# A change to a kernel

A Trainium2 kernel in Tile for eight cores. Each change is traced through the code before it is run; then its result is given, and at the end why.

## The reference

~~~python
import numpy as np
import jax
import jax.numpy as jnp
def _softmax(x, axis=-1):
    return jax.nn.softmax(x, axis=axis)
def _gelu(x):
    return jax.nn.gelu(x, approximate=True)
def _silu(x):
    return jax.nn.silu(x)
def _sigmoid(x):
    return jax.nn.sigmoid(x)
def _layernorm(x, axis=-1, eps=1e-05):
    m = jnp.mean(x, axis=axis, keepdims=True)
    v = jnp.var(x, axis=axis, keepdims=True)
    return (x - m) / jnp.sqrt(v + eps)
def _scatter_add(tgt, idx, src, axis=0):
    return tgt.at[idx].add(src)
def _segment_sum(src, seg, n):
    return jax.ops.segment_sum(src, seg, n)
kernel_name = 'mk_adaln_ffn_d1_seqx_r4_bf0c65'
def setup_float32(seed: int=0):
    np.random.seed(seed)
    _w = jnp.asarray
    def _rec_inputs():
        import jax
        import jax.numpy as jnp
        _rk = jax.random.key(0)
        x = -0.000125 + 0.9999 * jax.random.normal(jax.random.fold_in(_rk, 1), (32, 64, 1024), jnp.float32)
        _lenS = 64 - jax.random.randint(jax.random.fold_in(_rk, 7), (32,), 0, max(1, 64 // 4) + 1, jnp.int32)
        _lenS2 = 64 - jax.random.randint(jax.random.fold_in(_rk, 8), (32,), 0, max(1, 64 // 4) + 1, jnp.int32)
        cond_128 = 0.0061147 + 1.02565 * jax.random.normal(jax.random.fold_in(_rk, 11), (32, 128), jnp.float32)
        fside_S_0 = -0.022604 + 0.987366 * jax.random.normal(jax.random.fold_in(_rk, 12), (64,), jnp.float32)
        return (x, cond_128, fside_S_0)
    x, cond_128, fside_S_0 = _rec_inputs()
    def _L0_cond_setup():
        import jax, jax.numpy as jnp
        import numpy as np
        from jax import lax
        N, C_IN, L = (32, 64, 1024)
        C_OUT, K, GROUPS = (64, 9, 4)
        C_DIM, PAD, STRIDE = (128, 4, 1)
        key = jax.random.key(0)
        k1, k2, k3, k4, k5 = jax.random.split(key, 5)
        x = jax.random.normal(k1, (N, C_IN, L), dtype=jnp.float32)
        c = jax.random.normal(k2, (N, C_DIM), dtype=jnp.float32)
        weight = jax.random.normal(k3, (C_OUT, C_IN // GROUPS, K), dtype=jnp.float32)
        c_weight = jax.random.normal(k4, (C_OUT, C_DIM), dtype=jnp.float32)
        bias = jax.random.normal(k5, (C_OUT,), dtype=jnp.float32)
        return {'x': x, 'c': c, 'weight': weight, 'c_weight': c_weight, 'bias': bias}
    _L0_cond_all = _L0_cond_setup()
    _L0_cond_in = {k: v for k, v in _L0_cond_all.items() if k in ('weight', 'c_weight')}
    del _L0_cond_all
    def _L0_ffn_setup():
        import jax, jax.numpy as jnp
        import numpy as np
        IN_F = 1024
        OUT_F = 1024
        RANK = 8
        NUM_EXPERTS = 64
        TOP_K = 16
        ROUTER_DIM = 16
        ALPHA = 32
        SCALING = ALPHA / TOP_K
        BOTTLENECK = NUM_EXPERTS * RANK
        key = jax.random.key(0)
        ks = jax.random.split(key, 5)
        x = jax.random.normal(ks[0], (4, 1024, IN_F), dtype=jnp.float32)
        bound_a = float(np.sqrt(6.0 / IN_F))
        A_w = jax.random.uniform(ks[1], (BOTTLENECK, IN_F), jnp.float32, -bound_a, bound_a)
        B_w = jax.random.normal(ks[2], (OUT_F, BOTTLENECK), dtype=jnp.float32) * 0.02
        Wq_w = jax.random.normal(ks[3], (ROUTER_DIM, IN_F), dtype=jnp.float32) * 0.02
        keys = jax.random.normal(ks[4], (NUM_EXPERTS, ROUTER_DIM), dtype=jnp.float32) * 0.01
        return {'x': x, 'A_w': A_w, 'B_w': B_w, 'Wq_w': Wq_w, 'keys': keys}
    _L0_ffn_all = _L0_ffn_setup()
    _L0_ffn_in = {k: v for k, v in _L0_ffn_all.items() if k in ('A_w', 'B_w', 'Wq_w', 'keys')}
    del _L0_ffn_all
    return {'x': x, 'cond_128': cond_128, 'fside_S_0': fside_S_0, 'L0_cond_weight': _L0_cond_in['weight'], 'L0_cond_c_weight': _L0_cond_in['c_weight'], 'L0_ffn_A_w': _L0_ffn_in['A_w'], 'L0_ffn_B_w': _L0_ffn_in['B_w'], 'L0_ffn_Wq_w': _L0_ffn_in['Wq_w'], 'L0_ffn_keys': _L0_ffn_in['keys']}
def reference_float32(x, cond_128, fside_S_0, L0_cond_weight, L0_cond_c_weight, L0_ffn_A_w, L0_ffn_B_w, L0_ffn_Wq_w, L0_ffn_keys):
    import jax
    import jax.numpy as jnp
    def _L0_cond_ref(x, c, weight, c_weight, bias):
        import jax, jax.numpy as jnp
        import numpy as np
        from jax import lax
        N, C_IN, L = (32, 64, 1024)
        C_OUT, K, GROUPS = (64, 9, 4)
        C_DIM, PAD, STRIDE = (128, 4, 1)
        out = lax.conv_general_dilated(x, weight, window_strides=(STRIDE,), padding=[(PAD, PAD)], dimension_numbers=('NCH', 'OIH', 'NCH'), feature_group_count=GROUPS)
        ctx = jnp.einsum('nd,od->no', c, c_weight)
        out = out + ctx[:, :, None] + bias[None, :, None]
        return out
    def _L0_ffn_ref(x, A_w, B_w, Wq_w, keys):
        import jax, jax.numpy as jnp
        import numpy as np
        IN_F = 1024
        OUT_F = 1024
        RANK = 8
        NUM_EXPERTS = 64
        TOP_K = 16
        ROUTER_DIM = 16
        ALPHA = 32
        SCALING = ALPHA / TOP_K
        BOTTLENECK = NUM_EXPERTS * RANK
        q = jnp.einsum('bsd,rd->bsr', x, Wq_w)
        scores = jnp.einsum('bsr,er->bse', q, keys)
        top_vals, top_idx = jax.lax.top_k(scores, TOP_K)
        top_w = jax.nn.softmax(top_vals, axis=-1)
        gate = jnp.sum(jax.nn.one_hot(top_idx, NUM_EXPERTS, dtype=top_w.dtype) * top_w[..., None], axis=-2)
        z = jnp.einsum('bsd,nd->bsn', x, A_w)
        z = z.reshape(*z.shape[:-1], NUM_EXPERTS, RANK)
        z_gated = (z * gate[..., None]).reshape(*z.shape[:-2], BOTTLENECK)
        out = jnp.einsum('bsn,on->bso', z_gated, B_w) * SCALING
        return out
    x = x + _L0_ffn_ref(_L0_cond_ref(x, cond_128, L0_cond_weight, L0_cond_c_weight, fside_S_0), L0_ffn_A_w, L0_ffn_B_w, L0_ffn_Wq_w, L0_ffn_keys)
    return x
_drawn_inputs = setup_float32
def setup_float32(seed=0):
    import zlib
    import numpy as np
    out = dict(_drawn_inputs(seed))
    spreads = {}
    factors = {}
    for name, (base, spread) in spreads.items():
        noise = np.random.default_rng([zlib.crc32(name.encode()), seed]).standard_normal(out[name].shape)
        drawn = base * np.exp(spread * noise) if base else spread * noise
        out[name] = jnp.asarray(drawn.astype(out[name].dtype))
    for name, factor in factors.items():
        out[name] = (out[name] * factor).astype(out[name].dtype)
    return out
def setup_inputs():
    return {k: jnp.asarray(v).astype(jnp.bfloat16) for k, v in setup_float32(0).items()}
def reference(**inputs):
    out = reference_float32(**{k: v.astype(jnp.float32) for k, v in inputs.items()})
    return jax.tree.map(lambda v: v.astype(jnp.bfloat16), out)
~~~

## The kernel

This version passes the check below.

~~~python
import concourse.bass as bass
import concourse.tile as tile
from concourse import mybir
from concourse.libnrt import PhysicalAddress, logical_to_physical_core_id
from concourse.kernels.custom_comms.operand import get_peer_info
from concourse.masks import make_identity
BF = mybir.dt.bfloat16
F16 = mybir.dt.float16
F32 = mybir.dt.float32
I32 = mybir.dt.int32
ALU = mybir.AluOpType
ACTF = mybir.ActivationFunctionType
ET = mybir.EngineType
R = 8
NB = 4
L = 1024
HS = 2.0 ** -6
MS = 2.0 ** 8
XW = L + 8
NP = 4
N_WARM = 5
def input_shard_spec():
    ranks = ("core_a", "core_b", "hbm")
    return {"x": (ranks, None, None), "cond_128": (ranks, None)}
def kernel(tc, ins, outs):
    nc = tc.nc
    x, cond, bias = ins["x"], ins["cond_128"], ins["fside_S_0"]
    cw, ccw = ins["L0_cond_weight"], ins["L0_cond_c_weight"]
    A, B = ins["L0_ffn_A_w"], ins["L0_ffn_B_w"]
    Wq, keys = ins["L0_ffn_Wq_w"], ins["L0_ffn_keys"]
    out = outs[0]
    with (
        tc.sbuf_pool(name="consts", bufs=1) as cp,
        tc.sbuf_pool(name="work", bufs=2) as wp,
        tc.psum_pool(name="ps", bufs=1) as pp,
        tc.manual_schedule(engines={ET.PE, ET.SP, ET.Activation, ET.DVE}),
    ):
        xc = [cp.tile([128, 2, XW], BF, name=f"xc{i}") for i in range(2)]
        w_sb = cp.tile([64, 144], BF, name="w_sb")
        a_d = [cp.tile([128, 4, 256], BF, name=f"a_d{r}") for r in range(2)]
        Ad = A[:, :].rearrange("(a i r) (k f) -> k r i a f", i=32, r=4, k=4)
        a_sb = cp.tile([128, 2, 1024], BF, name="a_sb")
        Av = A[:, :].rearrange("(p rr) d -> p rr d", rr=4)
        nc.sync.dma_start(w_sb[:], cw[:, :, :].rearrange("o c k -> o (c k)"))
        for xt in xc:
            nc.vector.memset(xt[:, :, 0:4], 0.0)
            nc.vector.memset(xt[:, :, L + 3:XW], 0.0)
        ones = cp.tile([1, 128], BF, name="ones")
        nc.vector.memset(ones[:], 1.0)
        dummy = cp.tile([128, 512], BF, name="dummy")
        nc.vector.memset(dummy[:], 0.0)
        tiny = cp.tile([1, 1], F32, name="tiny")
        nc.scalar.activation(tiny[:], ones[:, 0:1], ACTF.Exp)
        xv = x[:, :, :].rearrange("n c l -> c n l")
        def load_x(n0, t):
            nc.sync.dma_start(xc[n0 // 2][t:128:2, :, 4 - t:4 - t + L], xv[:, n0:n0 + 2, :])
        b_sb = cp.tile([1, 64], BF, name="b_sb")
        cc_sb = cp.tile([68, 128], BF, name="cc_sb")
        keys_sb = cp.tile([64, 16], BF, name="keys_sb")
        wq_sb = cp.tile([16, 1024], BF, name="wq_sb")
        bw_sb = cp.tile([128, 8, 512], BF, name="bw_sb")
        xr = cp.tile([128, 2, 1024], BF, name="xr")
        Bv = B[:, :].rearrange("(ob p) n -> p ob n", p=128)
        xrv = x[:, :, :].rearrange("(t n) c l -> (n c) t l", t=2)
        def load_b(ob):
            nc.sync.dma_start(bw_sb[:, ob:ob + 2, :], Bv[:, ob:ob + 2, :])
        nc.sync.dma_start(cc_sb[0:64, :], ccw[:, :])
        load_x(0, 0)
        load_x(0, 1)
        nc.sync.dma_start(keys_sb[:], keys[:, :])
        nc.sync.dma_start(a_sb[:, 0, :], Av[:, 2, :])
        nc.sync.dma_start(wq_sb[:], Wq[:, :])
        nc.sync.dma_start(a_sb[:, 1, :], Av[:, 3, :])
        for r in range(2):
            for k in range(4):
                nc.sync.dma_start(a_d[r][32 * k:32 * k + 32], Ad[k, r])
        load_b(0)
        nc.sync.dma_start(xr[:, 0, :], xrv[:, 0, :])
        load_b(2)
        load_x(2, 0)
        load_x(2, 1)
        load_b(4)
        load_b(6)
        nc.sync.dma_start(xr[:, 1, :], xrv[:, 1, :])
        ident = cp.tile([128, 128], BF, name="ident")
        make_identity(nc, ident[:])
        nc.gpsimd.dma_start(cc_sb[64:68, :], cond[:, :])
        nc.gpsimd.dma_start(b_sb[:], bias[:].unsqueeze(0))
        w4 = cp.tile([64, 10, 16, 2], BF, name="w4")
        nc.vector.memset(w4[:, 0, :, 0], 0.0)
        nc.vector.memset(w4[:, 9, :, 1], 0.0)
        wv = w_sb[:].rearrange("o (c k) -> o k c", k=9)
        nc.vector.tensor_scalar_mul(w4[:, 1:10, :, 0], wv, HS)
        nc.vector.tensor_scalar_mul(w4[:, 0:9, :, 1], wv, HS)
        def warm(k, nm, tag):
            t = pp.tile([128, 512], F32, name=nm, tag=tag)
            for i in range(k):
                nc.tensor.matmul(t[:], lhsT=dummy[:, 0:128], rhs=dummy[:], start=True, stop=True)
        ht = cp.tile([128, 8, NB * 64], F16, name="ht")
        cb = cp.tile([128, NB, 64], F32, name="cb")
        def conv_tiles():
            return [pp.tile([128, 2, 8, 16], F32, name=f"cv{g}", tag=f"C{g}") for g in range(4)]
        def conv(ps, n0, n):
            for i, s in enumerate([2, 4, 0, 6, -2, 8, -4, 10]):
                q0, q1 = max(0, 2 - s), min(7, 11 - s)
                for g in range(4):
                    r = slice(g * 32, (g + 1) * 32)
                    nc.tensor.matmul(
                        ps[g][:, n, q0:q1 + 1, :].rearrange("m q o -> m (q o)"),
                        lhsT=xc[n0 // 2][r, n, s + 4:s + 5 + 8 * 127:8],
                        rhs=vr[r, s - 2 + q0:s - 1 + q1, :],
                        start=(i == 0), stop=(i == 7), skip_group_check=True,
                        tile_position=(g * 32, 0),
                    )
        def conv_evac(ps, n0, gs=range(4)):
            for g in gs:
                dst = ht[:, :, n0 * 64:(n0 + 2) * 64].rearrange("m q (n o) -> m n q o", n=2)
                c = cb[:, n0:n0 + 2, g * 16:(g + 1) * 16]
                nc.vector.tensor_tensor(
                    out=dst[:, :, :, g * 16:(g + 1) * 16], in0=ps[g][:],
                    in1=c.unsqueeze(2).to_broadcast([128, 2, 8, 16]), op=ALU.add,
                )
        atp = [cp.tile([128, 8, 128], BF, name=f"atp{r}") for r in range(2)]
        atd = [[cp.tile([128, 128, 2], BF, name=f"atd{r}{u}") for u in range(4)] for r in range(2)]
        bt = [cp.tile([128, 4, 256], BF, name=f"bt{h}") for h in range(NP)]
        bv = bw_sb[:].rearrange("o b (j r) -> o b r j", r=4)
        a32 = [a[:].rearrange("p a f -> p (a f)").bitcast(I32).rearrange(
            "p (b m u) -> p u b m", b=4, u=4) for a in a_d]
        def tr_d(r, u):
            nc.vector.transpose(
                atd[r][u][:].rearrange("m j e -> m (j e)").bitcast(I32), a32[r][:, u])
        av = a_sb[:].rearrange("j r (m p) -> j r p m", p=8)
        def tr_a(r, tag):
            tp = pp.tile([128, 8, 128], BF, name="tp", tag=tag)
            for q in range(8):
                nc.tensor.transpose(tp[:, q, :], av[:, r, 7 - q, :], ident[:])
            return tp
        def ev_a(r, tp, eng):
            eng(atp[r][:], tp[:])
        def tr_b(ob, tag):
            tp = pp.tile([128, 4, 256], BF, name="tpb", tag=tag)
            for r in range(4):
                for i in range(2):
                    nc.tensor.transpose(
                        tp[:, r, i * 128:(i + 1) * 128], bv[:, ob + i, r, :], ident[:])
            return tp
        def ev_b(ob, tp, eng):
            eng(bt[ob // 2][:], tp[:])
        act, dve = nc.scalar.copy, nc.vector.tensor_copy
        zg = cp.tile([128, 4, NB * 64], BF, name="zg")
        y = cp.tile([128, 2, NP, 256], BF, name="y")
        ybuf = cp.tile([128, R - 1, 2, NP, 256], BF, name="ybuf")
        def scores(t):
            tok = slice(t * 128, (t + 1) * 128)
            sc = pp.tile([128, 64], F32, name="sc", tag="G")
            for q in range(8):
                nc.tensor.matmul(sc[:], lhsT=ht[:, q, tok], rhs=mt[:, q, :],
                                 start=(q == 0), stop=(q == 7))
            return sc
        class Router:
            def __init__(self, sc):
                self.sc = sc
                self.m1 = wp.tile([128, 8], F32, name="m1")
                nc.vector.max(self.m1[:], sc[:])
                self.nm = wp.tile([128, 1], F32, name="nm")
                self.s1 = wp.tile([128, 64], F32, name="s1")
                nc.vector.tensor_scalar_mul(self.nm[:], self.m1[:, 0:1], -1.0 / (HS * MS))
                nc.vector.match_replace(self.s1[:], self.m1[:], sc[:], -3.0e38)
            def exp(self):
                self.e1 = wp.tile([128, 64], F32, name="e1")
                nc.scalar.activation(self.e1[:], self.sc[:], ACTF.Exp, bias=self.nm[:],
                                     scale=1.0 / (HS * MS))
            def top(self):
                self.m2 = wp.tile([128, 8], F32, name="m2")
                nc.vector.max(self.m2[:], self.s1[:])
                self.s2 = wp.tile([128, 64], F32, name="s2")
                nc.vector.match_replace(self.s2[:], self.m2[:], self.s1[:], -3.0e38)
            def gates(self):
                self.g = wp.tile([128, 64, 2], BF, name="g")
                self.gs = wp.tile([128, 1], F32, name="gs")
                nc.vector.scalar_tensor_tensor(
                    out=self.g[:], in0=self.s2[:].unsqueeze(2).to_broadcast([128, 64, 2]),
                    scalar=-3.0e38, in1=self.e1[:].unsqueeze(2).to_broadcast([128, 64, 2]),
                    op0=ALU.is_le, op1=ALU.mult, accum_out=self.gs[:],
                )
            def recip(self):
                self.rs = wp.tile([128, 1], F32, name="rs")
                nc.vector.reciprocal(self.rs[:], self.gs[:])
        def z_tiles(tags):
            return [pp.tile([128, k, 128], F32, name=f"zp{i}", tag=tag)
                    for i, (tag, k) in enumerate(zip(tags, (2, 1, 1)))]
        def ffn_p(t, z, r):
            for q in range(8):
                nc.tensor.matmul(z[0][:, r, :], lhsT=atp[r][:, q, :],
                                 rhs=ht[:, q, t * 128:(t + 1) * 128],
                                 start=(q == 0), stop=(q == 7))
        def ffn_d(t, z, r, us=range(4)):
            for u in us:
                for e in range(2):
                    nc.tensor.matmul(
                        z[1 + r][:, 0, :], lhsT=atd[r][u][:, :, e],
                        rhs=ht[:, 7 - 2 * u - e, t * 128:(t + 1) * 128],
                        start=(u == 0 and e == 0), stop=(u == 3 and e == 1),
                    )
        def expand(r):
            gp = pp.tile([128, 128], F32, name="gp", tag="G")
            nc.tensor.matmul(gp[:], lhsT=r.g[:].rearrange("k e r -> k (e r)"), rhs=ident[:],
                             start=True, stop=True)
            r.gs2 = wp.tile([128, 128], F32, name="gs2")
            nc.scalar.mul(r.gs2[:], gp[:], 4.0 / HS)
        def gating(t, z, r, i):
            tok = slice(t * 128, (t + 1) * 128)
            r0, k = [(2, 2), (0, 1), (1, 1)][i]
            nc.vector.tensor_tensor(
                out=zg[:, r0:r0 + k, tok], in0=z[i][:],
                in1=r.gs2[:].unsqueeze(1).to_broadcast([128, k, 128]), op=ALU.mult,
            )
        def ffn_out(t, h, tag):
            tok = slice(t * 128, (t + 1) * 128)
            op = pp.tile([128, 256], F32, name="op", tag=tag)
            for nb in range(4):
                nc.tensor.matmul(
                    op[:], lhsT=zg[:, nb, tok], rhs=bt[h][:, nb, :],
                    start=(nb == 0), stop=(nb == 3),
                )
            return op
        def y_evac(t, h, op, r):
            nc.vector.scalar_tensor_tensor(
                out=y[:, t, h, :], in0=op[:], scalar=r.rs[:],
                in1=xr[:, t, h * 256:(h + 1) * 256], op0=ALU.mult, op1=ALU.add,
            )
        warm(N_WARM, "warm0", "G")
        vr = cp.tile([128, 10, 16], BF, name="vr")
        vps = pp.tile([128, 10, 16], F32, name="vps", tag="T1")
        for j in range(10):
            for g in range(4):
                nc.tensor.matmul(
                    vps[g * 32:(g + 1) * 32, j, :],
                    lhsT=w4[:, j].rearrange("o c t -> o (c t)"),
                    rhs=ident[0:64, g * 16:(g + 1) * 16], start=True, stop=True,
                    skip_group_check=True, tile_position=(0, g * 32),
                )
        nc.vector.tensor_copy(vr[:], vps[:])
        ctp = pp.tile([128, 128], BF, name="ctp", tag="Z")
        warm(1, "warm1", "G")
        nc.tensor.transpose(ctp[:, 0:68], cc_sb[:], ident[0:68, 0:68])
        ct = cp.tile([128, 68], BF, name="ct")
        nc.scalar.copy(ct[:], ctp[:, 0:68])
        warm(1, "warm2", "G")
        cv = conv_tiles()
        conv(cv, 0, 0)
        cbp = pp.tile([128, NB, 64], F32, name="cbp", tag="Z")
        for n in range(NB):
            nc.tensor.matmul(
                cbp[:, n, :], lhsT=ct[:, 64 + n:65 + n].to_broadcast([128, 128]),
                rhs=ct[:, 0:64], start=(n == 0), stop=False, skip_group_check=True,
            )
        nc.tensor.matmul(
            cbp[:], lhsT=ones[:], rhs=b_sb[:].unsqueeze(1).to_broadcast([1, NB, 64]),
            start=False, stop=True, skip_group_check=True,
        )
        nc.scalar.mul(cb[:], cbp[:], HS)
        conv(cv, 0, 1)
        conv_evac(cv, 0)
        ktp = pp.tile([128, 128], BF, name="ktp", tag="G")
        nc.tensor.transpose(ktp[0:16, 0:64], keys_sb[:], ident[0:64, 0:64])
        kt = cp.tile([16, 64], BF, name="kt")
        nc.scalar.mul(kt[:], ktp[0:16, 0:64], MS)
        a0 = tr_a(0, "T0")
        mtp = pp.tile([128, 8, 64], F32, name="mtp", tag="G")
        wqv = wq_sb[:].rearrange("r (m p) -> r p m", p=8)
        for q in range(8):
            nc.tensor.matmul(mtp[:, q, :], lhsT=wqv[:, 7 - q, :], rhs=kt[:], start=True, stop=True)
        mt = cp.tile([128, 8, 64], F16, name="mt")
        nc.scalar.copy(mt[:], mtp[:])
        a1 = tr_a(1, "T1")
        ev_a(0, a0, act)
        ev_a(1, a1, dve)
        warm(1, "warm3", "G")
        r0 = Router(scores(0))
        r0.exp()
        tr_d(0, 0)
        tr_d(0, 1)
        r0.top()
        tr_d(0, 2)
        r0.gates()
        tr_d(0, 3)
        r0.recip()
        z = z_tiles(["C0", "C1", "C2"])
        ffn_p(0, z, 0)
        b0 = tr_b(0, "T0")
        ev_b(0, b0, act)
        ffn_p(0, z, 1)
        ffn_d(0, z, 0)
        for u in range(4):
            tr_d(1, u)
        expand(r0)
        ffn_d(0, z, 1)
        for i in range(3):
            gating(0, z, r0, i)
        b1 = tr_b(2, "T1")
        ev_b(2, b1, act)
        op = ffn_out(0, 0, "Z")
        y_evac(0, 0, op, r0)
        cv = conv_tiles()
        conv(cv, 2, 0)
        op = ffn_out(0, 1, "T0")
        y_evac(0, 1, op, r0)
        conv(cv, 2, 1)
        conv_evac(cv, 2)
        b2 = tr_b(4, "T1")
        ev_b(4, b2, act)
        b3 = tr_b(6, "Z")
        ev_b(6, b3, act)
        r1 = Router(scores(1))
        r1.exp()
        op = ffn_out(0, 2, "T0")
        y_evac(0, 2, op, r0)
        r1.top()
        r1.gates()
        r1.recip()
        z = z_tiles(["C0", "C1", "C2"])
        ffn_p(1, z, 0)
        op = ffn_out(0, 3, "T1")
        y_evac(0, 3, op, r0)
        ffn_p(1, z, 1)
        expand(r1)
        ffn_d(1, z, 0)
        ffn_d(1, z, 1)
        for i in range(3):
            gating(1, z, r1, i)
        for h in range(NP):
            op = ffn_out(1, h, ["C3", "Z", "T0", "T1"][h])
            y_evac(1, h, op, r1)
        with tc.collective(
            replica_groups=[list(range(R))], shared_outs=[ybuf[:]], sems=4 * NP
        ) as cc:
            ov = out[:, :, :].rearrange(
                "(r t n) c (h l) -> t h (n c) r l", r=R, t=2, h=NP)
            for arm in tc.SwitchCoreId([ET.Pool, ET.SP], n=128):
                rank = arm.logical % R
                base = arm.logical - rank
                pas = [
                    PhysicalAddress.from_phys(
                        logical_to_physical_core_id(base + r, arm.node_id_4, trn_type="TRN2"),
                        node_id=arm.node_id_4)
                    for r in range(R)
                ]
                peers = [get_peer_info(pas[r], pas[0]) for r in range(R)]
                near = [r for r in range(1, R) if peers[r].peer_dma_mask == 0xFFFF]
                far = [r for r in range(1, R) if peers[r].peer_dma_mask != 0xFFFF]
                pieces = [(t, h) for t in range(2) for h in range(NP)]
                if rank:
                    peer = peers[rank]
                    for i, (t, h) in enumerate(pieces):
                        cc.remote_dma(
                            ybuf[:, rank - 1, t, h, :], y[:, t, h, :],
                            remote_sem=cc.sems[2 * i + (rank in far)],
                            pid=peer.peer_pid, routing_id=peer.peer_routing_id,
                            dma_engine_mask=peer.peer_dma_mask,
                        )
                else:
                    cc.wait_entry_barrier(synchronizes=[ybuf[:]])
                    def own(i):
                        t, h = pieces[i]
                        nc.sync.dma_start(ov[t, h, :, 0, :], y[:, t, h, :])
                    def theirs(i, k, grp):
                        t, h = pieces[i]
                        total = sum(bin(peers[r].peer_dma_mask).count("1") for r in grp)
                        cc.wait_inc(cc.sems[2 * i + k], total,
                                    acquire=[ybuf[:, r - 1, t, h, :] for r in grp])
                        lo = 0
                        for j in range(1, len(grp) + 1):
                            if j == len(grp) or grp[j] != grp[j - 1] + 1:
                                a, b = grp[lo], grp[j - 1] + 1
                                nc.sync.dma_start(ov[t, h, :, a:b, :], ybuf[:, a - 1:b - 1, t, h, :])
                                lo = j
                    for i in range(len(pieces)):
                        own(i)
                        theirs(i, 0, near)
                        if i:
                            theirs(i - 1, 1, far)
                    theirs(len(pieces) - 1, 1, far)
~~~

## The check

Each version is built for the chip and then run in the instruction-level simulator with its race detector on. The run must end, and the outputs must be finite and agree with the reference within bounds. A version can fail by a data race, a semaphore race, a deadlock, NaN or inf, wrong values, a read of memory that it has not written, or a refusal by the build. The simulator fills memory that was never written with NaN and refuses most reads of bytes that still belong to an earlier tile. Tile gives a tile its slot at its first write; tiles of one tag take their slots in the order in which the code first writes them, while other ready work may be reordered; a deadlock over slots is found when the kernel is built.

## Change 1, to the kernel above

~~~diff
--- before.py
+++ after.py
@@ -45,16 +45,16 @@
         for xt in xc:
             nc.vector.memset(xt[:, :, 0:4], 0.0)
             nc.vector.memset(xt[:, :, L + 3:XW], 0.0)
-        ones = cp.tile([1, 128], BF, name="ones")
-        nc.vector.memset(ones[:], 1.0)
+        scale = cp.tile([128, 128], BF, name="scale")
+        nc.vector.memset(scale[:], HS)
         dummy = cp.tile([128, 512], BF, name="dummy")
         nc.vector.memset(dummy[:], 0.0)
         tiny = cp.tile([1, 1], F32, name="tiny")
-        nc.scalar.activation(tiny[:], ones[:, 0:1], ACTF.Exp)
+        nc.scalar.activation(tiny[:], scale[0:1, 0:1], ACTF.Exp)
         xv = x[:, :, :].rearrange("n c l -> c n l")
         def load_x(n0, t):
             nc.sync.dma_start(xc[n0 // 2][t:128:2, :, 4 - t:4 - t + L], xv[:, n0:n0 + 2, :])
-        b_sb = cp.tile([1, 64], BF, name="b_sb")
+        b_sb = cp.tile([128, 64], BF, name="b_sb")
         cc_sb = cp.tile([68, 128], BF, name="cc_sb")
         keys_sb = cp.tile([64, 16], BF, name="keys_sb")
         wq_sb = cp.tile([16, 1024], BF, name="wq_sb")
@@ -64,9 +64,9 @@
         xrv = x[:, :, :].rearrange("(t n) c l -> (n c) t l", t=2)
         def load_b(ob):
             nc.sync.dma_start(bw_sb[:, ob:ob + 2, :], Bv[:, ob:ob + 2, :])
-        nc.sync.dma_start(cc_sb[0:64, :], ccw[:, :])
         load_x(0, 0)
         load_x(0, 1)
+        nc.sync.dma_start(cc_sb[0:64, :], ccw[:, :])
         nc.sync.dma_start(keys_sb[:], keys[:, :])
         nc.sync.dma_start(a_sb[:, 0, :], Av[:, 2, :])
         nc.sync.dma_start(wq_sb[:], Wq[:, :])
@@ -82,10 +82,10 @@
         load_b(4)
         load_b(6)
         nc.sync.dma_start(xr[:, 1, :], xrv[:, 1, :])
+        nc.gpsimd.dma_start(cc_sb[64:68, :], cond[:, :])
+        nc.gpsimd.dma_start(b_sb[0:128:32, :], bias[:].unsqueeze(0).to_broadcast([4, 64]))
         ident = cp.tile([128, 128], BF, name="ident")
         make_identity(nc, ident[:])
-        nc.gpsimd.dma_start(cc_sb[64:68, :], cond[:, :])
-        nc.gpsimd.dma_start(b_sb[:], bias[:].unsqueeze(0))
         w4 = cp.tile([64, 10, 16, 2], BF, name="w4")
         nc.vector.memset(w4[:, 0, :, 0], 0.0)
         nc.vector.memset(w4[:, 9, :, 1], 0.0)
@@ -96,8 +96,7 @@
             t = pp.tile([128, 512], F32, name=nm, tag=tag)
             for i in range(k):
                 nc.tensor.matmul(t[:], lhsT=dummy[:, 0:128], rhs=dummy[:], start=True, stop=True)
-        ht = cp.tile([128, 8, NB * 64], F16, name="ht")
-        cb = cp.tile([128, NB, 64], F32, name="cb")
+        ht = cp.tile([128, NB * 64, 8], F16, name="ht")
         def conv_tiles():
             return [pp.tile([128, 2, 8, 16], F32, name=f"cv{g}", tag=f"C{g}") for g in range(4)]
         def conv(ps, n0, n):
@@ -109,17 +108,31 @@
                         ps[g][:, n, q0:q1 + 1, :].rearrange("m q o -> m (q o)"),
                         lhsT=xc[n0 // 2][r, n, s + 4:s + 5 + 8 * 127:8],
                         rhs=vr[r, s - 2 + q0:s - 1 + q1, :],
-                        start=(i == 0), stop=(i == 7), skip_group_check=True,
+                        start=(i == 0), stop=False, skip_group_check=True,
                         tile_position=(g * 32, 0),
                     )
-        def conv_evac(ps, n0, gs=range(4)):
-            for g in gs:
-                dst = ht[:, :, n0 * 64:(n0 + 2) * 64].rearrange("m q (n o) -> m n q o", n=2)
-                c = cb[:, n0:n0 + 2, g * 16:(g + 1) * 16]
-                nc.vector.tensor_tensor(
-                    out=dst[:, :, :, g * 16:(g + 1) * 16], in0=ps[g][:],
-                    in1=c.unsqueeze(2).to_broadcast([128, 2, 8, 16]), op=ALU.add,
-                )
+        def conv_bias(ps, n0, n):
+            for g in range(4):
+                nc.tensor.matmul(
+                    ps[g][:, n].rearrange("m q o -> m (q o)"),
+                    lhsT=ct[:, 64 + n0 + n:65 + n0 + n].to_broadcast([128, 128]),
+                    rhs=ct[:, g * 16:(g + 1) * 16].unsqueeze(1).to_broadcast([128, 8, 16]),
+                    start=False, stop=False, skip_group_check=True,
+                )
+            for g in range(4):
+                nc.tensor.matmul(
+                    ps[g][:, n].rearrange("m q o -> m (q o)"),
+                    lhsT=scale[g * 32:g * 32 + 1, :],
+                    rhs=b_sb[g * 32:g * 32 + 1, g * 16:(g + 1) * 16].unsqueeze(1)
+                    .to_broadcast([1, 8, 16]),
+                    start=False, stop=True, skip_group_check=True, tile_position=(g * 32, 0),
+                )
+        def conv_evac(ps, n0, n, engs):
+            for g in range(4):
+                k = (n0 + n) * 64 + g * 16
+                engs[g](ht[:, k:k + 16, :].rearrange("m o q -> m q o"), ps[g][:, n])
+        def tok(t, q):
+            return ht[:, 128 * t:128 * t + 128, q]
         atp = [cp.tile([128, 8, 128], BF, name=f"atp{r}") for r in range(2)]
         atd = [[cp.tile([128, 128, 2], BF, name=f"atd{r}{u}") for u in range(4)] for r in range(2)]
         bt = [cp.tile([128, 4, 256], BF, name=f"bt{h}") for h in range(NP)]
@@ -151,10 +164,9 @@
         y = cp.tile([128, 2, NP, 256], BF, name="y")
         ybuf = cp.tile([128, R - 1, 2, NP, 256], BF, name="ybuf")
         def scores(t):
-            tok = slice(t * 128, (t + 1) * 128)
             sc = pp.tile([128, 64], F32, name="sc", tag="G")
             for q in range(8):
-                nc.tensor.matmul(sc[:], lhsT=ht[:, q, tok], rhs=mt[:, q, :],
+                nc.tensor.matmul(sc[:], lhsT=tok(t, q), rhs=mt[:, q, :],
                                  start=(q == 0), stop=(q == 7))
             return sc
         class Router:
@@ -192,14 +204,14 @@
         def ffn_p(t, z, r):
             for q in range(8):
                 nc.tensor.matmul(z[0][:, r, :], lhsT=atp[r][:, q, :],
-                                 rhs=ht[:, q, t * 128:(t + 1) * 128],
+                                 rhs=tok(t, q),
                                  start=(q == 0), stop=(q == 7))
         def ffn_d(t, z, r, us=range(4)):
             for u in us:
                 for e in range(2):
                     nc.tensor.matmul(
                         z[1 + r][:, 0, :], lhsT=atd[r][u][:, :, e],
-                        rhs=ht[:, 7 - 2 * u - e, t * 128:(t + 1) * 128],
+                        rhs=tok(t, 7 - 2 * u - e),
                         start=(u == 0 and e == 0), stop=(u == 3 and e == 1),
                     )
         def expand(r):
@@ -209,18 +221,18 @@
             r.gs2 = wp.tile([128, 128], F32, name="gs2")
             nc.scalar.mul(r.gs2[:], gp[:], 4.0 / HS)
         def gating(t, z, r, i):
-            tok = slice(t * 128, (t + 1) * 128)
+            ts = slice(t * 128, (t + 1) * 128)
             r0, k = [(2, 2), (0, 1), (1, 1)][i]
             nc.vector.tensor_tensor(
-                out=zg[:, r0:r0 + k, tok], in0=z[i][:],
+                out=zg[:, r0:r0 + k, ts], in0=z[i][:],
                 in1=r.gs2[:].unsqueeze(1).to_broadcast([128, k, 128]), op=ALU.mult,
             )
         def ffn_out(t, h, tag):
-            tok = slice(t * 128, (t + 1) * 128)
+            ts = slice(t * 128, (t + 1) * 128)
             op = pp.tile([128, 256], F32, name="op", tag=tag)
             for nb in range(4):
                 nc.tensor.matmul(
-                    op[:], lhsT=zg[:, nb, tok], rhs=bt[h][:, nb, :],
+                    op[:], lhsT=zg[:, nb, ts], rhs=bt[h][:, nb, :],
                     start=(nb == 0), stop=(nb == 3),
                 )
             return op
@@ -242,41 +254,31 @@
                 )
         nc.vector.tensor_copy(vr[:], vps[:])
         ctp = pp.tile([128, 128], BF, name="ctp", tag="Z")
-        warm(1, "warm1", "G")
+        warm(2, "warm1", "G")
+        cv = conv_tiles()
+        conv(cv, 0, 0)
         nc.tensor.transpose(ctp[:, 0:68], cc_sb[:], ident[0:68, 0:68])
         ct = cp.tile([128, 68], BF, name="ct")
-        nc.scalar.copy(ct[:], ctp[:, 0:68])
-        warm(1, "warm2", "G")
-        cv = conv_tiles()
-        conv(cv, 0, 0)
-        cbp = pp.tile([128, NB, 64], F32, name="cbp", tag="Z")
-        for n in range(NB):
-            nc.tensor.matmul(
-                cbp[:, n, :], lhsT=ct[:, 64 + n:65 + n].to_broadcast([128, 128]),
-                rhs=ct[:, 0:64], start=(n == 0), stop=False, skip_group_check=True,
-            )
-        nc.tensor.matmul(
-            cbp[:], lhsT=ones[:], rhs=b_sb[:].unsqueeze(1).to_broadcast([1, NB, 64]),
-            start=False, stop=True, skip_group_check=True,
-        )
-        nc.scalar.mul(cb[:], cbp[:], HS)
-        conv(cv, 0, 1)
-        conv_evac(cv, 0)
+        nc.scalar.mul(ct[:, 0:64], ctp[:, 0:64], HS)
+        nc.scalar.copy(ct[:, 64:68], ctp[:, 64:68])
         ktp = pp.tile([128, 128], BF, name="ktp", tag="G")
         nc.tensor.transpose(ktp[0:16, 0:64], keys_sb[:], ident[0:64, 0:64])
         kt = cp.tile([16, 64], BF, name="kt")
         nc.scalar.mul(kt[:], ktp[0:16, 0:64], MS)
-        a0 = tr_a(0, "T0")
+        conv(cv, 0, 1)
+        conv_bias(cv, 0, 0)
+        conv_evac(cv, 0, 0, [dve, dve, act, act])
         mtp = pp.tile([128, 8, 64], F32, name="mtp", tag="G")
         wqv = wq_sb[:].rearrange("r (m p) -> r p m", p=8)
         for q in range(8):
             nc.tensor.matmul(mtp[:, q, :], lhsT=wqv[:, 7 - q, :], rhs=kt[:], start=True, stop=True)
         mt = cp.tile([128, 8, 64], F16, name="mt")
+        conv_bias(cv, 0, 1)
         nc.scalar.copy(mt[:], mtp[:])
+        conv_evac(cv, 0, 1, [dve, dve, dve, act])
+        a0 = tr_a(0, "T0")
+        ev_a(0, a0, act)
         a1 = tr_a(1, "T1")
-        ev_a(0, a0, act)
-        ev_a(1, a1, dve)
-        warm(1, "warm3", "G")
         r0 = Router(scores(0))
         r0.exp()
         tr_d(0, 0)
@@ -286,14 +288,15 @@
         r0.gates()
         tr_d(0, 3)
         r0.recip()
+        ev_a(1, a1, act)
         z = z_tiles(["C0", "C1", "C2"])
         ffn_p(0, z, 0)
         b0 = tr_b(0, "T0")
         ev_b(0, b0, act)
-        ffn_p(0, z, 1)
         ffn_d(0, z, 0)
         for u in range(4):
             tr_d(1, u)
+        ffn_p(0, z, 1)
         expand(r0)
         ffn_d(0, z, 1)
         for i in range(3):
@@ -304,10 +307,13 @@
         y_evac(0, 0, op, r0)
         cv = conv_tiles()
         conv(cv, 2, 0)
+        conv_bias(cv, 2, 0)
         op = ffn_out(0, 1, "T0")
         y_evac(0, 1, op, r0)
         conv(cv, 2, 1)
-        conv_evac(cv, 2)
+        conv_bias(cv, 2, 1)
+        for n in range(2):
+            conv_evac(cv, 2, n, [dve, dve, act, act])
         b2 = tr_b(4, "T1")
         ev_b(4, b2, act)
         b3 = tr_b(6, "Z")
~~~

### Trace

1. The diff, hunk by hunk.
 - `ones` [1,128] becomes `scale` [128,128] filled with `HS`; the dummy `Exp` reads `scale[0:1, 0:1]`.
 - `b_sb` grows to [128,64]; its DMA now fills partitions 0, 32, 64, 96.
 - The `ccw` load moves behind two `load_x` calls; two Pool DMAs move ahead of `make_identity`.
 - `ht` becomes [128, 256, 8]; `cb` and `cbp` (tag Z) go.
 - `conv` ends with `stop=False`; `conv_bias` adds eight matmuls per `n` into banks C0..C3; `conv_evac` is a plain copy per `n`, on DVE or ACT.
 - `tok` becomes a function; local slices become `ts`.
 - The main sequence is reordered: `conv(cv,0,0)`, transposes, `conv(cv,0,1)`, `conv_bias(cv,0,0)`, evacuation, `mtp`, `conv_bias(cv,0,1)`, evacuation. `tr_a`, `ev_a` and `ffn_p(0, z, 1)` move.
 - For images 2 and 3, `conv_bias` follows each `conv`; evacuation comes after both.

2. `scale` and `b_sb`. Who writes the bytes that `scale[g*32:g*32+1, :]` and `b_sb[g*32:g*32+1, g*16:(g+1)*16]` read? `nc.vector.memset(scale[:], HS)` covers all 128 partitions. `b_sb[0:128:32, :]` is partitions 0, 32, 64, 96, each receiving all 64 bias values from a source repeated four times. For g=0, 1, 3 the rows read are 0, 32 and 96, all written. The destination steps partitions in dim 0 only and names each element once. `HS` = 2^-6 is exact in bf16. Closed by the two writes.

3. Scaling. `w4` carries `HS`. `nc.scalar.mul(ct[:, 0:64], ctp[:, 0:64], HS)` scales the context weights only; columns 64:68 are copied, so the product carries one `HS`. The bias product is `HS * b`. All three terms agree with the former `nc.scalar.mul(cb[:], cbp[:], HS)`.

4. Layout of `ht`. Evacuation uses `k = (n0 + n) * 64 + g * 16`: for n0=0, n=0, g=0 it is 0; for n0=0, n=1, g=2 it is 96; for n0=2, n=1, g=3 it is 240, covering 240:256. Destination `m o q -> m q o` is [128,8,16] with steps 1 and 8, matching `ps[g][:, n]`. `tok(t, q)` takes 128 token positions at step 8, the same (n, o) order as before. Every `ht` byte of tile t is written before `scores(t)`. The F16 SBUF output is legal for both engines, and no old-form `ht` index remains in the printed code.

5. Operands of `conv_bias`. The first matmul has K=128, M=128, N=8*16=128, with a zero-step `lhsT` of the kind `cbp` had. The second has K=1 at rows 0, 32, 64 or 96 with `tile_position=(g * 32, 0)`, agreeing with the operands' start partition. The output is 512 bytes inside one 1 KiB tile in bank Cg, which is within a bank. Do different row tiles write one bank together? Bank Cg receives only row tile g and a full-array matmul; the full-array one uses row group g as well. The four row tiles write four different banks. No collision is shown.

6. Written bits in the first pair: does `conv_bias(cv, 0, 0)` add to the convolution of image 0?
 - `conv(cv, 0, 0)`: i=0, s=2 gives q0=0, q1=7. `start=True` clears bank Cg and writes columns 0:128. The next trips accumulate: s=4 has q0=0, q1=7; s=10 (last) has q0=0, q1=1. Image 0's sum is complete apart from bias, with its bits set.
 - `conv(cv, 0, 1)`: `start=(i == 0)` does not depend on n, so it is true again in the same bank, for columns 128:256. The Trainium skill (PSUM page) states that a `first_mm` matmul clears the bits of the whole 2 KiB bank on the quadrants it writes, whichever bytes it writes, and leaves the data. M=128, so all four quadrants are cleared. Image 0's data stays, with its bits now clear.
 - `conv_bias(cv, 0, 0)`: the context matmul has `start=False` onto columns 0:128. The same page states that a matmul without `first_mm` overwrites where the bit is clear. Context replaces the convolution for all 128 partitions and all 128 columns, in each of the four banks. The K=1 matmul then adds bias to that.

 The result is `ht` for image 0 of every core = HS * (context + bias), without convolution. This is finite and initialised, so no NaN or unwritten read follows.

7. Can a tile boundary or another order save it? Both images share one `cv` from one `conv_tiles()` call: `cv{g}` is [128, 2, 8, 16] F32, 1 KiB, hence one bank. PE is in `manual_schedule`, and matmuls complete in program order, so `conv(cv, 0, 1)` precedes `conv_bias(cv, 0, 0)` every time. `skip_group_check=True` does not change the bits. The earlier version had finished accumulating image 0 before the second start; that condition no longer holds.

8. Image 1. `conv_bias(cv, 0, 0)` carries no start, so image 1's bits survive. Evacuating `n=0` does not touch bits. `conv_bias(cv, 0, 1)` therefore adds correctly.

9. Images 2 and 3. `conv_bias(cv, 2, 0)` comes before `conv(cv, 2, 1)`, so image 2 is complete before its bits are cleared. Image 3's bias follows its own convolution. This pair is right; only the first pair has the fault.

10. Size of the error. A convolution value sums 16*9 = 144 unit-scale products, about 12 in deviation; context sums 128, about 11. Roughly half the variance of `h` is missing for image 0, and its values become constant along L apart from channel. Router scores and the 16 chosen experts change too. With A's deviation near 0.044, z is about 23; gates near 1/16 over 128 terms, B at 0.02 and a factor of 2 give an FFN term near 0.6 beside a unit residual. A quarter of all outputs is off by some tenths, beyond bf16 rounding by far.

11. Slots and order. Tag G: `ktp` is read by ACT (`kt`), then `mtp` is written. ACT meanwhile waits for `conv_bias(cv, 0, 0)`, which PE issues before `mtp`. `conv_bias(cv, 0, 1)` waits for the n=0 readers, queued on ACT before the `mtp` copy and on DVE before the n=1 copies. Tag T0: `a0` is evacuated before `b0`. Tag T1: `vps` has been read by DVE before `a1`; `a1` is evacuated on ACT after `r0.exp`, and that needs only `scores(0)` and DVE's `nm`. Tag Z: `ctp` is read before `op`. No cycle appears.

12. `ffn_p(0, z, 1)` now follows `ffn_d(0, z, 0)`. Its start clears the bits of r=0's half, but that group's eight matmuls are done and are only read afterwards. No loss.

13. Weighing. The certain fault on every schedule is step 6: the second start in a shared bank before the first image's last accumulations. It raises no error and yields finite wrong numbers. No build refusal, race or deadlock was found ahead of it. The forecast is wrong values in the first image of each core's four.

Verdict before the run: it gives wrong values (chance of passing: 9 in 100).

### Result

The version gave wrong values.

~~~text
AssertionError: relative error 2.579926e-01 > 2e-2
assert 0.25799262527993155 < 0.02
~~~

## Trying a fix

Step 6 found this fault: the second `start=(i == 0)` clears image 0's bits, so `conv_bias(cv, 0, 0)` overwrites its convolution. That accounts for relative error 2.579926e-01 (0.25799262527993155) against the bound 2e-2 (0.02). The repair must start each bank once per `conv_tiles()`.

~~~diff
--- before.py
+++ after.py
@@ -109,5 +109,5 @@
                         lhsT=xc[n0 // 2][r, n, s + 4:s + 5 + 8 * 127:8],
                         rhs=vr[r, s - 2 + q0:s - 1 + q1, :],
-                        start=(i == 0), stop=False, skip_group_check=True,
+                        start=(i == 0 and n == 0), stop=False, skip_group_check=True,
                         tile_position=(g * 32, 0),
                     )
~~~

Image n=0 starts each bank and clears all its bits. Image n=1 then finds columns 128:256 clear, and its first trip, s=2, covers q 0 to 7 and overwrites them; later trips and both biases add. Images 2 and 3 behave alike. No instruction, tile or wait is added, so slots and order stay as they were. The remaining risk is a second numeric fault hidden behind the large error; the bias scaling and the `ht` indices show none. Chance of passing: 93 in 100.

The patched version passed the check.

The run confirms that one start per bank, with the changed order kept, brings the error within bounds; the patched version was not run on a chip. The patch cures the fault, adds no wait and gives up no part of the change. The cause's "must start each bank once per `conv_tiles()`" is false: images 2 and 3 had two starts and were right, since `conv_bias(cv, 2, 0)` came before `conv(cv, 2, 1)`.

## Why change 1 failed

The deciding rule comes from the Trainium skill's PSUM page: a `first_mm` matmul clears the written bits of its whole 2 KiB bank on the quadrants it writes, and a matmul without it overwrites where the bit is clear. Before the change, each image's sum was finished before the next start, and DVE added the bias at evacuation. By that page a chip would give the same wrong numbers with no error; not run there.

The trace in hindsight. The forecast of wrong values was right, by the true cause. Step 6 decided it, with step 7 fixing the order on PE and step 9 showing why the pair of images 2 and 3 was sound. Step 10's "some tenths" is a rough estimate of output values; the single relative error does not check it. The pass of the patched version, which changes only the start, bears out step 6 and shows that no deadlock of the kind that step 11 looked for stopped the run. No deciding step rested on left-out lines.

To carry over. When a change adds matmuls to an accumulation or reorders matmuls around it, check that no other `start=True` matmul on the same PSUM bank and quadrants, even for other columns, is issued between the group's first matmul and its last.
